# A change to a kernel

A Trainium2 kernel in raw Bass. Each change is traced through the code before it is run; then its result is given, and at the end why.

## The inputs

From the reference program:

~~~python
kernel_name = 'mk_adaln_d1_jaxref_r2_35e9e3'
~~~

The reference program's inputs, by name, type and shape:

~~~text
L0_attn_x: float32 [4, 2048, 512]
L0_attn_Wq: float32 [512, 512]
L0_attn_bq: float32 [512]
L0_attn_Wk: float32 [512, 512]
L0_attn_bk: float32 [512]
L0_attn_Wv: float32 [512, 512]
L0_attn_bv: float32 [512]
L0_attn_Wo: float32 [512, 512]
L0_attn_bo: float32 [512]
L0_ffn_weight: float32 [512, 512]
L0_ffn_bias: float32 [512]
L0_c: float32 [4, 512]
L0_wmod: float32 [512, 3072]
~~~

## The kernel

This version passes the check below. Parts that the changes do not touch are left out, as marked.

~~~python
from contextlib import ExitStack
import concourse.bass as bass
from concourse import mybir
def adaln_block(nc, x, wq, wk, wv, wo, wffn, wmod, c_t, bq_t, bk_t, bv_t, bo, bffn, out):
    f32 = mybir.dt.float32
    f32r = mybir.dt.float32r
    fp8 = mybir.dt.float8e4
    ALU = mybir.AluOpType
    ACT = mybir.ActivationFunctionType
    AX = mybir.AxisListType.X
    P = 128
    NB, S, D = x.shape
    KB = D // P
    TT = 4
    CT = TT * P
    CB = S // CT
    NCH = NB * CB
    BLK = 32
    NBLK = D // BLK
# ... lines 20 to 24 left out
    LN_EXP_SET = "natural_log_exp_and_others"
    GELU_SET = "gelu_apprx_tanh_and_others"
    K_, V_, Q_ = range(3)
# ... lines 28 to 37 left out
    with ctx:
        def sb(name, shape, dt=f32):
            return ctx.enter_context(nc.sbuf_tensor(name, shape, dt))
        def sem(name):
            return ctx.enter_context(nc.semaphore(name))
        w_hi = sb("w_hi", [P, 3, KB, D], f32r)
        w_lo = sb("w_lo", [P, 3, KB, D], f32r)
# ... lines 45 to 52 left out
        u_hi, u_lo = hu_hi[:, 1], hu_lo[:, 1]
        ek = sb("ek", [P, CT])
        eq = sb("eq", [P, CT])
        q_ring = sb("q_ring", [P, CB, KB, CT])
        ltb = sb("ltb", [P, 4, CT])
        lt = ltb[:, 0:2]
        tb = ltb[:, 2:4]
        xb = sb("xb", [P, 2, D])
        h2 = sb("h2", [P, 2, D])
        y8 = sb("y8", [P, 2, D], fp8)
        xd_hi = sb("xd_hi", [P, 2, KB, P], f32r)
        xd_lo = sb("xd_lo", [P, 2, KB, P], f32r)
        ysc = sb("ysc", [P, D])
        rows = sb("rows", [P, 5, D])
        ident = sb("ident", [P, P])
        sel = sb("sel", [64, P], f32r)
        bo_rows = sb("bo_rows", [64, D], f32r)
        sa_hl = sb("sa_hl", [P, KB, 2, NB], f32r)
# ... lines 71 to 90 left out
        na = sb("na", [P, KB])
# ... lines 92 to 95 left out
        amax = sb("amax", [P, TT, NBLK])
        s64 = sb("s64", [P, TT, NBLK])
        r64 = sb("r64", [P, TT, NBLK])
        qkv_ps = [ctx.enter_context(nc.psum_tensor(f"qkv_ps{i}", [P, CT], f32)) for i in range(3)]
        ta_ps = [ctx.enter_context(nc.psum_tensor(f"ta_ps{i}", [P, CT], f32)) for i in range(2)]
        tx_ps = ctx.enter_context(nc.psum_tensor("tx_ps", [P, CT], f32))
# ... lines 102 to 107 stand in the diff
        w_ld = [sem(f"w_ld{i}") for i in range(3)]
        wmod_ld = [sem(f"wmod_ld{i}") for i in range(6)]
        wffn_ld, bo_ld, bf_ld = sem("wffn_ld"), sem("bo_ld"), sem("bf_ld")
        xb_ld = [sem(f"xb_ld{i}") for i in range(2)]
        rows_st = sem("rows_st")
# ... lines 113 to 120 stand in the diff
        sta_ok = sem("sta_ok")
        rsa_ok = sem("rsa_ok")
        xn_ok = sem("xn_ok")
        ca_ok = sem("ca_ok")
        t_done = sem("t_done")
        hhi_ok, hlo_ok = sem("hhi_ok"), sem("hlo_ok")
        mm_done = sem("mm_done")
        ek_e, eq_e = sem("ek_e"), sem("eq_e")
        k_ok, v_ok, q_ok = sem("k_ok"), sem("v_ok"), sem("q_ok")
        kv_s = sem("kv_s")
        x_ok, ln_ok, r0_ok, t_ok, u_ok, uhi_ok = map(
            sem, ("x_ok", "ln_ok", "r0_ok", "t_ok", "u_ok", "uhi_ok"))
        gelu_ok, gg_ok = sem("gelu_ok"), sem("gg_ok")
        stb_ok = sem("stb_ok")
        rsb_ok = sem("rsb_ok")
        qn = sem("qn")
        xd_ok, x2b_ok, xhi_ok = map(sem, ("xd_ok", "x2b_ok", "xhi_ok"))
        START = 1
        r1_ok, ulo_ok, o_done, x2_ok, xt_done, xlo_ok, f_done, y_ok, fin_ok = from_start = [
            sem(s) for s in ("r1_ok", "ulo_ok", "o_done", "x2_ok", "xt_done", "xlo_ok", "f_done", "y_ok", "fin_ok")]
        block = ctx.enter_context(nc.Block())
# ... lines 142 to 148 stand in the diff
        @block.sync
        def _(sp):
            def load_xa(j):
                wait_apart(sp, t_done, KB * (j + 1))
                sp.dma_start(xa[:, :, :], x_v[(j + 1) & (NCH - 1)]).then_inc(xa_ld, 16)
            def load_xb(i, t):
                sp.wait_ge(x2_ok, START + (TT * i + t - 1 if t >= 2 else TT * i))
                sp.dma_start(xb[:, t % 2, :], x_v[i][:, t, :]).then_inc(xb_ld[t % 2], 16)
            def store(i, t, gs):
                sp.wait_ge(fin_ok, START + TT * i + t + 1)
                sp.dma_start(out_v[i][:, t, :], xg[:, gs, t, :]).then_inc(out_st[t], 16)
# ... lines 160 to 192 left out
            with nc.sync.Fori(1, NB) as n:
                load_rows(n - 1)
                with nc.sync.Fori(0, CB) as c:
                    j = n * CB + c
                    i = j - CB
                    load_xa(j)
                    for t in range(TT):
                        load_xb(i, t)
# ... lines 201 to 212 stand in the diff
                load_xb(i + 1, 3)
                store(i, 3, slot(i))
            for t in range(TT):
                store(NCH - 1, t, slot(NCH - 1))
            for t in range(TT):
                sp.wait_ge(out_st[t], 16 * (START + NCH))
        @block.tensor
        def _(pe):
            def product(psum, parts, start=True, stop=True):
                for m, (a, b) in enumerate(parts):
                    last = pe.matmul(psum, a, b, start=start and m == 0, stop=stop and m == len(parts) - 1)
# ... lines 224 to 226 left out
            def transpose_a(j, kb):
# ... lines 228 to 231 left out
                for t in range(TT):
                    last = pe.transpose(ta_ps[kb % 2][:, t * P:(t + 1) * P], xa[:, t, kb * P:(kb + 1) * P], ident[:, :])
                last.then_inc(t_done, 1)
            def qkv(j, fb, which, hs=0):
# ... lines 236 to 238 left out
                for kb in range(KB):
# ... lines 240 to 242 left out
                    last = product(qkv_ps[which][:, :], split3(w_hi[:, which, kb, f], w_lo[:, which, kb, f],
# ... lines 244 to 246 left out
            def attn_out(i, t, banks):
                if t == 0:
                    pe.wait_ge(uhi_ok, KB * (i + 1))
                    pe.wait_ge(ulo_ok, START + KB * (i + 1))
                k = slice(t * P, (t + 1) * P)
                product(banks[t][:, :],
                        [p for kb in range(KB) for p in split3(u_hi[:, kb, k], u_lo[:, kb, k],
                                                               wo_hi[:, kb, :], wo_lo[:, kb, :])]
                        + [(sel[:, :], bo_rows[:, :])]).then_inc(o_done, 1)
            def transpose_x(i, t):
                pe.wait_ge(xd_ok, TT * i + t + 1)
                pe.wait_ge(xlo_ok, START + TT * i + t)
                for kb in range(KB):
                    last = pe.transpose(tx_ps[:, kb * P:(kb + 1) * P], h2[:, t % 2, kb * P:(kb + 1) * P], ident[:, :])
                last.then_inc(xt_done, 1)
# ... lines 262 to 267 left out
            def mod_row(psum, wm):
                for kb in range(KB):
                    last = pe.matmul(psum[0:NB, :], st[:, kb, :], wm[:, kb, :], start=kb == 0, stop=kb == KB - 1)
                return last
            def row_to_columns(m):
                for ob in range(KB):
                    col = (m * KB + ob) * NB
                    last = pe.transpose(tx_ps[:, col:col + NB], h2[0:NB, m, ob * P:(ob + 1) * P], ident[0:NB, 0:NB])
                last.then_inc(col_ok, 1)
# ... lines 277 to 284 stand in the diff
            pe.wait_ge(silu_v, 3)
            pe.wait_ge(wmod_ld[1], 16)
            mod_row(o_ps[0], q_ring[:, 3]).then_inc(casa_ok, 1)
            pe.wait_ge(ident_ok, 2)
            transpose_a(0, 0)
            transpose_a(0, 1)
            pe.wait_ge(casa_cp, 1)
# ... lines 292 to 296 left out
            for fb in range(KB):
                for which in (K_, V_, Q_):
                    if fb == 0:
                        pe.wait_ge(w_hi_ok, which + 1)
                        pe.wait_ge(w_lo_ok, which + 1)
                    if fb == KB - 1 and which == Q_:
                        transpose_a(1, 2)
                        transpose_a(1, 3)
                    qkv(0, fb, which)
                    if fb == 0 and which == K_:
                        pe.wait_ge(casa_cp, 2)
                        row_to_columns(1)
# ... lines 309 to 325 stand in the diff
            pe.wait_ge(row_cp, KB)
            for kb in range(KB):
                if kb == 3:
                    pe.wait_ge(wd_lo_ok, 1)
                for t in range(TT):
                    last = pe.transpose(WD_BANKS[kb][:, t * P:(t + 1) * P], g[:, t, kb * P:(kb + 1) * P], ident[:, :])
                last.then_inc(wd_t, 1)
# ... lines 333 to 347 left out
            with nc.tensor.Fori(1, NB) as n:
                with nc.tensor.Fori(0, CB) as c:
# ... lines 350 to 357 left out
                    def ffn_(t):
                        if t < 2:
                            pe.wait_ge(gelu_ok, TT * i + t + 3)
                        else:
                            pe.wait_ge(y_ok, START + TT * i + t - 1)
                        ffn(i, t)
                    for fb in range(2):
                        for which in (K_, V_, Q_):
                            qkv(j, fb, which)
# ... lines 367 to 378 stand in the diff
                    qkv(j, 3, Q_)
                    transpose_a(j + 1, 0)
                    transpose_a(j + 1, 1)
# ... lines 382 to 384 left out
                    transpose_a(j + 1, 3)
                    ffn_(3)
            pe.wait_ge(k_ok, KB * NCH)
# ... lines 388 to 411 stand in the diff
                act.wait_ge(t_done, KB * j + kb + 1)
                if kb == 0:
                    if free is not None:
                        act.wait_ge(mm_done, free)
                    act.wait_ge(ca_ok, j + 1)
                nc.scalar.activation(hu_hi[:, hs, kb, :], ta_ps[kb % 2][:, :], ACT.Identity,
                                     scale=ca_cur[:, kb:kb + 1]).then_inc(hhi_ok, 1)
            def exp_of(j, fb, which):
# ... lines 420 to 430 left out
                nc.scalar.activation(e[:, :], e[:, :], ACT.Identity, bias=1.0, scale=-1.0).then_inc(done, 1)
            def log_x(i, c, fb):
                act.wait_ge(x_ok, KB * i + fb + 1)
                act.wait_ge(r1_ok, START + (KB * i + fb - 1 if fb else KB * i))
                nc.scalar.activation(lt[:, fb % 2, :], q_ring[:, c, fb, :], ACT.Ln, bias=1.0).then_inc(ln_ok, 1)
# ... lines 436 to 447 stand in the diff
                act.wait_ge(out_st[t], 16 * (START + stored))
                nc.scalar.activation(xg[:, gs, t, :], bank[:, :], ACT.Gelu_apprx_tanh).then_inc(gelu_ok, 1)
            def xd_high(i, t):
                act.wait_ge(xt_done, START + TT * i + t + 1)
                act.wait_ge(f_done, START + (TT * i + t - 1 if t else TT * i))
                nc.scalar.activation(xd_hi[:, t % 2, :, :].rearrange(flat), tx_ps[:, :],
                                     ACT.Identity).then_inc(xhi_ok, 1)
# ... lines 455 to 486 left out
            with nc.scalar.Fori(1, NB) as n:
                act.wait_ge(bcur_ok, n + 1)
                with nc.scalar.Fori(0, CB) as c:
# ... lines 490 to 504 left out
                    exp_of(j, 1, K_)
                    u_high(i, 3, n - 1)
                    exp_of(j, 1, Q_)
                    nc.scalar.preload_act_table_set(GELU_SET)
                    for t in range(TT):
                        gelu(i, t, 1, o_ps[t % 2], i)
                    nc.scalar.preload_act_table_set(LN_EXP_SET)
# ... lines 512 to 519 stand in the diff
                    h_high(j + 1, 1)
# ... lines 521 to 531 stand in the diff
            for fb in range(2):
                first_recip(i, fb)
            u_high(i, 0, NB - 1)
            log_x(i, 0, 2)
            first_recip(i, 2)
            u_high(i, 1, NB - 1)
            log_x(i, 0, 3)
# ... lines 539 to 567 stand in the diff
                wait_apart(pool, sta_ok, 5 * (j + 1))
# ... lines 569 to 577 stand in the diff
                    pool.wait_ge(rows_ld, 16 * (n + 1))
                wait_apart(pool, gelu_ok, TT * i + t + 1)
                nc.gpsimd.tensor_tensor(xg[:, gs, t, :], xg[:, gs, t, :], rows[:, GA, :], ALU.mult).then_inc(gg_ok, 1)
            def rstd_b(i, t):
                s = TT * i + t
                wait_apart(pool, stb_ok, 2 * s + 2)
                nc.gpsimd.tensor_scalar(veb[:, t:t + 1], mvb[:, t, 1:2], LN_EPS, None, ALU.add).then_inc(rsb_ok, 1)
                pool.wait_ge(rsb_ok, 2 * s + 1)
                nc.gpsimd.tensor_tensor(rsb[:, t:t + 1], veb[:, t:t + 1], mhalf[:, 0:1], ALU.pow).then_inc(rsb_ok, 1)
            def dequant(i, t):
                s = TT * i + t
                wait_apart(pool, qn, 6 * s + 6)
                nc.gpsimd.tensor_tensor(h2[:, t % 2, :].rearrange("p (b e) -> p b e", e=BLK),
                                        y8[:, t % 2, :].rearrange("p (b e) -> p b e", e=BLK),
                                        s64[:, t, :].unsqueeze(2).to_broadcast([P, NBLK, BLK]),
                                        ALU.mult).then_inc(xd_ok, 1)
            def add_bias(i, t, gs):
                wait_apart(pool, qn, 6 * (TT * i + t) + 6)
                nc.gpsimd.tensor_tensor(xg[:, gs, t, :], xg[:, gs, t, :], rows[:, GBB, :], ALU.add).then_inc(x2b_ok, 1)
            def final(i, t, gs):
                s = TT * i + t
                pool.wait_ge(y_ok, START + s + 1)
                wait_apart(pool, x2b_ok, s + 1)
                nc.gpsimd.tensor_tensor(xg[:, gs, t, :], xg[:, gs, t, :], ysc[:, :], ALU.add).then_inc(fin_ok, 1)
# ... lines 602 to 611 left out
            rstd_a(0)
            rstd_a(1)
            with nc.gpsimd.Fori(1, CB) as j:
                rstd_a(j + 1)
            with nc.gpsimd.Fori(1, NB) as n:
                with nc.gpsimd.Fori(0, CB) as c:
                    j = n * CB + c
# ... lines 619 to 684 stand in the diff
                dve.wait_ge(xa_ld, 16 * (j + 1))
                for t in range(TT):
                    last = nc.vector.bn_stats(st6a[:, t, :], xa[:, t, :])
                last.then_inc(sta_ok, 1)
# ... lines 689 to 691 left out
            def norm_a(j):
                dve.wait_ge(rsa_ok, 2 * (j + 1))
                dve.wait_ge(sta_ok, 5 * (j + 1))
                for t in range(TT):
                    nc.vector.tensor_scalar(xa[:, t, :], xa[:, t, :], mva[:, t, 0:1], rsa[:, t:t + 1],
                                            ALU.subtract, ALU.mult).then_inc(xn_ok, 1)
# ... lines 698 to 701 left out
            def h_low(j, kb, hs=0):
                dve.wait_ge(hhi_ok, KB * j + kb + 1)
                nc.vector.scalar_tensor_tensor(out=hu_lo[:, hs, kb, :], in0=ta_ps[kb % 2][:, :], scalar=ca_cur[:, kb:kb + 1],
                                               in1=hu_hi[:, hs, kb, :].bitcast(f32), op0=ALU.mult,
                                               op1=ALU.subtract).then_inc(hlo_ok, 1)
            def k_of(j, fb, c):
                dve.wait_ge(ek_e, 3 * (KB * j + fb) + 3)
                nc.vector.scalar_tensor_tensor(out=ek[:, :], in0=qkv_ps[K_][:, :], scalar=b_cur[:, BK1, fb:fb + 1],
                                               in1=ek[:, :], op0=ALU.add, op1=ALU.max,
                                               accum_out=k_acc[:, fb, bass.ds(c, 1)]).then_inc(k_ok, 1)
            def v_of(j, fb, c):
                dve.wait_ge(mm_done, 3 * (KB * j + fb) + 2)
                dve.wait_ge(k_ok, KB * j + fb + 1)
                nc.vector.scalar_tensor_tensor(out=ek[:, :], in0=qkv_ps[V_][:, :], scalar=b_cur[:, BV, fb:fb + 1],
                                               in1=ek[:, :], op0=ALU.add, op1=ALU.mult,
                                               accum_out=kv_acc[:, fb, bass.ds(c, 1)]).then_inc(v_ok, 1)
            def q_of(j, fb, c, i=None):
                dve.wait_ge(eq_e, 3 * (KB * j + fb) + 3)
                if i is not None:
                    dve.wait_ge(u_ok, KB * i + fb + 1)
                nc.vector.scalar_tensor_tensor(out=q_ring[:, c, fb, :], in0=qkv_ps[Q_][:, :],
                                               scalar=b_cur[:, BQ1, fb:fb + 1], in1=eq[:, :],
                                               op0=ALU.add, op1=ALU.max).then_inc(q_ok, 1)
            def batch_sums(n):
# ... lines 726 to 736 left out
                nc.vector.scalar_tensor_tensor(out=na[:, :], in0=kv[:, :], scalar=-1.0, in1=rk[:, :],
                                               op0=ALU.mult, op1=ALU.mult).then_inc(kv_s, 1)
            def x_of(i, c, fb):
# ... lines 740 to 788 stand in the diff
                dve.wait_ge(xhi_ok, TT * i + t + 1)
                nc.vector.tensor_tensor(xd_lo[:, t % 2, :, :].rearrange(flat), tx_ps[:, :],
                                        xd_hi[:, t % 2, :, :].rearrange(flat).bitcast(f32),
                                        ALU.subtract).then_inc(xlo_ok, 1)
            def y_of(i, t):
                dve.wait_ge(f_done, START + TT * i + t + 1)
                dve.wait_ge(fin_ok, START + TT * i + t)
                nc.vector.tensor_tensor(ysc[:, :], o_ps[t % 2][:, :], rows[:, GB, :], ALU.mult).then_inc(y_ok, 1)
# ... lines 797 to 831 left out
            nc.vector.tensor_copy(h2[0:NB, 1, :], o_ps[1][0:NB, :]).then_inc(casa_cp, 1)
            h_low(0, 2)
            h_low(0, 3)
            w_low(1)
            dve.wait_ge(col_ok, 2)
            sa_ps = tx_ps[:, KB * NB:2 * KB * NB].rearrange("p (k n) -> p k n", n=NB)
            nc.vector.tensor_copy(sa_hl[:, :, 0, :], sa_ps).then_inc(sa_ok, 1)
# ... lines 839 to 847 stand in the diff
            dve.wait_ge(bias_cp, 3)
            for m, dst in ((K_, BK), (V_, BV), (Q_, BQ)):
                nc.vector.tensor_tensor(b_all[:, :, dst, :], sum_ps[:, m, 0], b_all[:, :, dst, :], ALU.add).then_inc(bias_cp, 1)
            dve.wait_ge(bias_cp, 6)
            for src, dst in ((BK, BK1), (BQ, BQ1)):
                nc.vector.tensor_scalar(b_all[:, :, dst, :], b_all[:, :, src, :], 1.0, None,
                                        ALU.add).then_inc(bias_cp, 1)
# ... lines 855 to 926 left out
            with nc.vector.Fori(1, NB) as n:
# ... lines 928 to 930 left out
                with nc.vector.Fori(0, CB) as c:
# ... lines 932 to 938 left out
                    u_low(i, 0)
                    newton(i, c, 2)
                    v_of(j, 0, c)
                    u_low(i, 1)
                    newton(i, c, 3)
                    q_of(j, 0, c, i)
                    u_low(i, 2)
# ... lines 946 to 980 stand in the diff
            dve.wait_ge(kv_s, 6 * NB)
            i = NCH - CB
            for fb in range(KB):
                x_of(i, 0, fb)
            newton(i, 0, 0)
            newton(i, 0, 1)
            u_low(i, 0)
            newton(i, 0, 2)
            u_low(i, 1)
            newton(i, 0, 3)
# ... lines 991 to 1036 stand in the diff
           L0_attn_bo, L0_ffn_weight, L0_ffn_bias, L0_c, L0_wmod):
    import numpy as np
    import concourse.bacc as bacc
    from concourse.bass_utils import run_bass_kernel_spmd
# ... lines 1041 to 1056 left out
~~~

## The check

Each version is built for the chip and then run in the instruction-level simulator with its race detector on. The run must end, and the outputs must be finite and agree with the reference within bounds. A version can fail by a data race, a semaphore race, a deadlock, NaN or inf, wrong values, a read of memory that it has not written, or a refusal by the build. The simulator fills memory that was never written with NaN and refuses most reads of bytes that still belong to an earlier tile.

## Change 1, to the kernel above

~~~diff
--- before.py
+++ after.py
@@ -102,6 +102,8 @@
         o_ps = [ctx.enter_context(nc.psum_tensor(f"o_ps{i}", [P, D], f32)) for i in range(2)]
         WD_BANKS = [tx_ps, *o_ps, tx_ps]
         OUT_BANKS = [*qkv_ps, ta_ps[0]]
+        SAW_BANKS = [*o_ps, tx_ps]
+        SAW_ROOM = (h2[:, 0], h2[:, 1], ysc)
         MOD_ROWS = (GA, GB, SB, CB1)
         MOD_ROOM = ((2, q_ring[:, 1]), (5, q_ring[:, 2]), (3, ltb), (4, q_ring[:, 1]))
         c_ld, braw_ld, xa_ld, wo_ld, rows_ld = map(sem, ("c_ld", "braw_ld", "xa_ld", "wo_ld", "rows_ld"))
@@ -113,8 +115,8 @@
         out_st = [sem(f"out_st{i}") for i in range(TT)]
         mhalf_ok, ident_ok, silu_e, silu_v, w_hi_ok, w_lo_ok = map(
             sem, ("mhalf_ok", "ident_ok", "silu_e", "silu_v", "w_hi_ok", "w_lo_ok"))
-        casa_ok, casa_cp, col_ok, ca1_ok, sa_ok, bias_ok, bias_cp, bcur_ok = map(
-            sem, ("casa_ok", "casa_cp", "col_ok", "ca1_ok", "sa_ok", "bias_ok", "bias_cp", "bcur_ok"))
+        casa_ok, casa_cp, col_ok, ca1_ok, sa_ok, saw_ok, saw_cp, bias_ok, bias_cp, bcur_ok = map(
+            sem, ("casa_ok", "casa_cp", "col_ok", "ca1_ok", "sa_ok", "saw_ok", "saw_cp", "bias_ok", "bias_cp", "bcur_ok"))
         row_ok, row_cp, row_st, rows_fin, wd_q, wd_t, wd_hi_ok, wd_lo_ok, wo_hi_ok, wo_lo_ok, bo_hi_ok, bo_lo_ok, sel_ok = map(
             sem, ("row_ok", "row_cp", "row_st", "rows_fin", "wd_q", "wd_t", "wd_hi_ok", "wd_lo_ok", "wo_hi_ok", "wo_lo_ok",
                   "bo_hi_ok", "bo_lo_ok", "sel_ok"))
@@ -142,7 +144,7 @@
         slot = lambda j: j & 1
         flat = "p k t -> p (k t)"
         passed = {e: sem(f"passed_{name}") for name, e in
-                  (("sp", nc.sync), ("pool", nc.gpsimd), ("dve", nc.vector))}
+                  (("sp", nc.sync), ("pool", nc.gpsimd), ("dve", nc.vector), ("act", nc.scalar))}
         def wait_apart(eng, s, value):
             eng.wait_ge(s, value)
             eng.sem_inc(passed[eng], 1)
@@ -201,12 +203,14 @@
                     for t in range(TT):
                         store(i, t, 1)
             load_rows(NB - 1)
-            for t in range(TT):
-                load_xb(NCH - CB, t)
+            load_xb(NCH - CB, 0)
+            load_xb(NCH - CB, 1)
+            load_xb(NCH - CB, 2)
+            load_xb(NCH - CB, 3)
             with nc.sync.Fori(NCH - CB, NCH - 1) as i:
                 load_xb(i + 1, 0)
+                store(i, 0, slot(i))
                 load_xb(i + 1, 1)
-                store(i, 0, slot(i))
                 store(i, 1, slot(i))
                 store(i, 2, slot(i))
                 load_xb(i + 1, 2)
@@ -277,8 +281,6 @@
             def late_row(m):
                 grp, room = MOD_ROOM[m]
                 pe.wait_ge(wmod_ld[grp], 16)
-                if m == 1:
-                    pe.wait_ge(bias_cp, 6)
                 if m >= 2:
                     pe.wait_ge(row_cp, m - 1)
                 mod_row(o_ps[m % 2], room).then_inc(row_ok, 1)
@@ -309,17 +311,23 @@
                 if fb == 0:
                     pe.wait_ge(sa_ok, 2)
                     for which in range(3):
+                        for kb in range(KB):
+                            pe.matmul(SAW_BANKS[which][0:2 * NB, :], sa_hl[:, kb].rearrange("p h n -> p (h n)"),
+                                      w_hi[:, which, kb, :], start=kb == 0, stop=False)
+                            last = pe.matmul(SAW_BANKS[which][0:NB, :], sa_hl[:, kb, 0, :], w_lo[:, which, kb, :],
+                                             start=False, stop=kb == KB - 1)
+                        last.then_inc(saw_ok, 1)
+                    for which in range(3):
+                        pe.wait_ge(saw_cp, which + 1)
                         for ob in range(KB):
-                            f = slice(ob * P, (ob + 1) * P)
                             col = (which * KB + ob) * 2 * NB
-                            for kb in range(KB):
-                                pe.matmul(o_ps[1][:, col:col + 2 * NB], w_hi[:, which, kb, f],
-                                          sa_hl[:, kb].rearrange("p h n -> p (h n)"), start=kb == 0, stop=False)
-                                last = pe.matmul(o_ps[1][:, col:col + NB], w_lo[:, which, kb, f], sa_hl[:, kb, 0, :],
-                                                 start=False, stop=kb == KB - 1)
+                            last = pe.transpose(ta_ps[0][:, col:col + 2 * NB],
+                                                SAW_ROOM[which][0:2 * NB, ob * P:(ob + 1) * P],
+                                                ident[0:2 * NB, 0:2 * NB])
                     last.then_inc(bias_ok, 1)
                 late_row(fb)
                 if fb == KB - 2:
+                    pe.wait_ge(bias_cp, 6)
                     transpose_a(1, 0)
                     transpose_a(1, 1)
             pe.wait_ge(wd_q, 5 * TT)
@@ -367,12 +375,12 @@
                     for t in range(TT):
                         attn(t)
                     qkv(j, 2, K_)
+                    transpose_x(i, 0)
                     qkv(j, 2, V_)
-                    transpose_x(i, 0)
                     qkv(j, 2, Q_)
-                    qkv(j, 3, K_)
                     transpose_x(i, 1)
                     ffn_(0)
+                    qkv(j, 3, K_)
                     ffn_(1)
                     transpose_x(i, 2)
                     qkv(j, 3, V_)
@@ -388,24 +396,36 @@
             pe.wait_ge(v_ok, KB * NCH)
             pe.wait_ge(q_ok, KB * NCH)
             pe.wait_ge(hlo_ok, KB * (NCH + 1))
-            for t in range(TT):
-                attn_out(NCH - CB, t, OUT_BANKS)
+            def out(i, t):
+                if not (isinstance(i, int) and i == NCH - CB):
+                    pe.wait_ge(gelu_ok, TT * (i - 1) + t + 1)
+                attn_out(i, t, OUT_BANKS)
             def back(i, t):
                 pe.wait_ge(y_ok, START + (TT * i + t - 1))
                 ffn(i, t)
+            out(NCH - CB, 0)
+            out(NCH - CB, 1)
+            transpose_x(NCH - CB, 0)
             with nc.tensor.Fori(NCH - CB, NCH - 1) as i:
-                for t in range(3):
-                    transpose_x(i, t)
-                    back(i, t)
+                out(i, 2)
+                back(i, 0)
+                out(i, 3)
+                transpose_x(i, 1)
+                back(i, 1)
+                transpose_x(i, 2)
+                back(i, 2)
+                out(i + 1, 0)
                 transpose_x(i, 3)
-                for t in range(TT):
-                    pe.wait_ge(gelu_ok, TT * i + t + 1)
-                    attn_out(i + 1, t, OUT_BANKS)
-                    if t == 0:
-                        back(i, 3)
-            for t in range(TT):
-                transpose_x(NCH - 1, t)
-                back(NCH - 1, t)
+                out(i + 1, 1)
+                back(i, 3)
+                transpose_x(i + 1, 0)
+            i = NCH - 1
+            out(i, 2)
+            back(i, 0)
+            out(i, 3)
+            for t in range(1, TT):
+                transpose_x(i, t)
+                back(i, t)
         @block.scalar
         def _(act):
             def h_high(j, kb, hs=0, free=None):
@@ -436,12 +456,13 @@
             def first_recip(i, fb):
                 act.wait_ge(ln_ok, KB * i + fb + 1)
                 nc.scalar.activation(lt[:, fb % 2, :], lt[:, fb % 2, :], ACT.Exp, scale=-1.0).then_inc(r0_ok, 1)
-            def u_high(i, fb, n):
-                act.wait_ge(u_ok, KB * i + fb + 1)
+            def u_high(i, fb, n, u=None):
+                u = tb[:, fb % 2, :] if u is None else u
                 if fb == 0:
                     act.wait_ge(o_done, START + TT * i)
                     act.wait_ge(kv_s, 6 * (n + 1))
-                nc.scalar.activation(u_hi[:, fb, :], tb[:, fb % 2, :], ACT.Identity,
+                wait_apart(act, u_ok, KB * i + fb + 1)
+                nc.scalar.activation(u_hi[:, fb, :], u, ACT.Identity,
                                      scale=na[:, fb:fb + 1]).then_inc(uhi_ok, 1)
             def gelu(i, t, gs, bank, stored):
                 act.wait_ge(o_done, START + TT * i + t + 1)
@@ -512,8 +533,8 @@
                     exp_of(j, 2, K_)
                     xd_high(i, 0)
                     exp_of(j, 2, Q_)
+                    xd_high(i, 1)
                     exp_of(j, 3, K_)
-                    xd_high(i, 1)
                     xd_high(i, 2)
                     exp_of(j, 3, Q_)
                     h_high(j + 1, 0, 0, 3 * KB * (j + 1))
@@ -521,11 +542,8 @@
                     xd_high(i, 3)
                     h_high(j + 1, 2)
                     h_high(j + 1, 3)
-            def gelus(i):
-                nc.scalar.preload_act_table_set(GELU_SET)
-                for t in range(TT):
-                    gelu(i, t, slot(i), OUT_BANKS[t], i - 1)
-                nc.scalar.preload_act_table_set(LN_EXP_SET)
+            def gelu_(i, t):
+                gelu(i, t, slot(i), OUT_BANKS[t], i - 1)
             i = NCH - CB
             for fb in range(2):
                 log_x(i, 0, fb)
@@ -539,29 +557,38 @@
             first_recip(i, 3)
             u_high(i, 2, NB - 1)
             u_high(i, 3, NB - 1)
+            nc.scalar.preload_act_table_set(GELU_SET)
             act.wait_ge(t_done, KB * (NCH + 1))
-            gelus(i)
+            gelu_(i, 0)
+            gelu_(i, 1)
             with nc.scalar.Fori(0, CB - 1) as c:
                 i = c + (NCH - CB)
+                gelu_(i, 2)
+                xd_high(i, 0)
+                gelu_(i, 3)
+                nc.scalar.preload_act_table_set(LN_EXP_SET)
                 log_x(i + 1, c + 1, 0)
                 log_x(i + 1, c + 1, 1)
                 first_recip(i + 1, 0)
                 first_recip(i + 1, 1)
-                xd_high(i, 0)
-                u_high(i + 1, 0, NB - 1)
+                xd_high(i, 1)
                 log_x(i + 1, c + 1, 2)
+                log_x(i + 1, c + 1, 3)
                 first_recip(i + 1, 2)
-                xd_high(i, 1)
-                u_high(i + 1, 1, NB - 1)
-                log_x(i + 1, c + 1, 3)
                 first_recip(i + 1, 3)
-                u_high(i + 1, 2, NB - 1)
                 xd_high(i, 2)
-                u_high(i + 1, 3, NB - 1)
+                for fb in range(KB):
+                    u_high(i + 1, fb, NB - 1, q_ring[:, c + 1, fb, :])
+                nc.scalar.preload_act_table_set(GELU_SET)
+                gelu_(i + 1, 0)
                 xd_high(i, 3)
-                gelus(i + 1)
-            for t in range(TT):
-                xd_high(NCH - 1, t)
+                gelu_(i + 1, 1)
+            i = NCH - 1
+            gelu_(i, 2)
+            xd_high(i, 0)
+            gelu_(i, 3)
+            for t in range(1, TT):
+                xd_high(i, t)
         @block.gpsimd
         def _(pool):
             def rstd_a(j):
@@ -569,9 +596,10 @@
                 nc.gpsimd.tensor_scalar(vea[:, :], mva[:, :, 1], LN_EPS, None, ALU.add).then_inc(rsa_ok, 1)
                 pool.wait_ge(rsa_ok, 2 * j + 1)
                 nc.gpsimd.tensor_tensor(rsa[:, :], vea[:, :], mhalf[:, :], ALU.pow).then_inc(rsa_ok, 1)
-            def u_of(i, c, fb):
+            def u_of(i, c, fb, u=None):
+                u = tb[:, fb % 2, :] if u is None else u
                 wait_apart(pool, r1_ok, START + KB * i + fb + 1)
-                nc.gpsimd.tensor_tensor(tb[:, fb % 2, :], q_ring[:, c, fb, :], tb[:, fb % 2, :],
+                nc.gpsimd.tensor_tensor(u, q_ring[:, c, fb, :], tb[:, fb % 2, :],
                                         ALU.mult).then_inc(u_ok, 1)
             def gate(i, t, n, gs):
                 if t == 0:
@@ -619,66 +647,80 @@
                     i = j - CB
                     for fb in range(KB):
                         u_of(i, c, fb)
+                    rstd_a(j + 1)
                     gate(i, 0, n - 1, 1)
+                    gate(i, 1, n - 1, 1)
                     rstd_b(i, 0)
-                    gate(i, 1, n - 1, 1)
+                    gate(i, 2, n - 1, 1)
                     rstd_b(i, 1)
-                    gate(i, 2, n - 1, 1)
+                    gate(i, 3, n - 1, 1)
                     dequant(i, 0)
                     rstd_b(i, 2)
-                    gate(i, 3, n - 1, 1)
+                    add_bias(i, 0, 1)
                     dequant(i, 1)
-                    add_bias(i, 0, 1)
                     rstd_b(i, 3)
                     add_bias(i, 1, 1)
+                    final(i, 0, 1)
                     dequant(i, 2)
                     add_bias(i, 2, 1)
+                    final(i, 1, 1)
                     dequant(i, 3)
-                    final(i, 0, 1)
-                    rstd_a(j + 1)
                     add_bias(i, 3, 1)
-                    final(i, 1, 1)
                     final(i, 2, 1)
                     final(i, 3, 1)
             i = NCH - CB
             for fb in range(KB):
                 u_of(i, 0, fb)
-            def gates(i):
-                gate(i, 0, NB - 1, slot(i))
-                gate(i, 1, NB - 1, slot(i))
-                rstd_b(i, 0)
-                gate(i, 2, NB - 1, slot(i))
-                rstd_b(i, 1)
-                gate(i, 3, NB - 1, slot(i))
-                rstd_b(i, 2)
-                rstd_b(i, 3)
-            gates(i)
+            def gate_(i, t):
+                gate(i, t, NB - 1, slot(i))
+            gate_(i, 0)
+            gate_(i, 1)
+            rstd_b(i, 0)
+            dequant(i, 0)
+            rstd_b(i, 1)
             with nc.gpsimd.Fori(0, CB - 1) as c:
                 i = c + (NCH - CB)
                 gs = slot(i)
-                dequant(i, 0)
-                u_of(i + 1, c + 1, 0)
+                gate_(i, 2)
+                add_bias(i, 0, gs)
+                rstd_b(i, 2)
+                gate_(i, 3)
                 dequant(i, 1)
-                u_of(i + 1, c + 1, 1)
-                add_bias(i, 0, gs)
-                u_of(i + 1, c + 1, 2)
+                final(i, 0, gs)
+                rstd_b(i, 3)
+                add_bias(i, 1, gs)
                 dequant(i, 2)
-                u_of(i + 1, c + 1, 3)
-                add_bias(i, 1, gs)
-                dequant(i, 3)
-                final(i, 0, gs)
+                for fb in range(2):
+                    u_of(i + 1, c + 1, fb, q_ring[:, c + 1, fb, :])
                 add_bias(i, 2, gs)
                 final(i, 1, gs)
+                for fb in range(2, KB):
+                    u_of(i + 1, c + 1, fb, q_ring[:, c + 1, fb, :])
+                final(i, 2, gs)
+                dequant(i, 3)
+                gate_(i + 1, 0)
                 add_bias(i, 3, gs)
-                final(i, 2, gs)
+                rstd_b(i + 1, 0)
+                gate_(i + 1, 1)
+                dequant(i + 1, 0)
+                rstd_b(i + 1, 1)
                 final(i, 3, gs)
-                gates(i + 1)
             i, gs = NCH - 1, slot(NCH - 1)
-            for t in range(TT):
-                dequant(i, t)
-                add_bias(i, t, gs)
-            for t in range(TT):
-                final(i, t, gs)
+            gate_(i, 2)
+            add_bias(i, 0, gs)
+            rstd_b(i, 2)
+            gate_(i, 3)
+            dequant(i, 1)
+            final(i, 0, gs)
+            rstd_b(i, 3)
+            add_bias(i, 1, gs)
+            dequant(i, 2)
+            add_bias(i, 2, gs)
+            final(i, 1, gs)
+            dequant(i, 3)
+            add_bias(i, 3, gs)
+            final(i, 2, gs)
+            final(i, 3, gs)
         @block.vector
         def _(dve):
             def stats_a(j):
@@ -740,49 +782,63 @@
                 dve.wait_ge(q_ok, KB * i + fb + 1)
                 nc.vector.tensor_scalar(q_ring[:, c, fb, :], q_ring[:, c, fb, :], kse[:, fb:fb + 1], X_CAP,
                                         ALU.mult, ALU.min).then_inc(x_ok, 1)
+            def newton_a(i, c, fb, freed):
+                dve.wait_ge(r0_ok, KB * i + fb + 1)
+                dve.wait_ge(*freed)
+                nc.vector.scalar_tensor_tensor(out=tb[:, fb % 2, :], in0=q_ring[:, c, fb, :], scalar=1.0,
+                                               in1=lt[:, fb % 2, :], op0=ALU.add, op1=ALU.mult).then_inc(t_ok, 1)
+            def newton_b(i, fb):
+                dve.wait_ge(t_ok, KB * i + fb + 1)
+                nc.vector.scalar_tensor_tensor(out=tb[:, fb % 2, :], in0=tb[:, fb % 2, :], scalar=2.0,
+                                               in1=lt[:, fb % 2, :], op0=ALU.subtract, op1=ALU.mult).then_inc(r1_ok, 1)
             def newton(i, c, fb):
                 s = KB * i + fb
-                dve.wait_ge(r0_ok, s + 1)
-                dve.wait_ge(ulo_ok, START + (s - 1 if fb else s))
-                nc.vector.scalar_tensor_tensor(out=tb[:, fb % 2, :], in0=q_ring[:, c, fb, :], scalar=1.0,
-                                               in1=lt[:, fb % 2, :], op0=ALU.add, op1=ALU.mult).then_inc(t_ok, 1)
-                dve.wait_ge(t_ok, s + 1)
-                nc.vector.scalar_tensor_tensor(out=tb[:, fb % 2, :], in0=tb[:, fb % 2, :], scalar=2.0,
-                                               in1=lt[:, fb % 2, :], op0=ALU.subtract, op1=ALU.mult).then_inc(r1_ok, 1)
-            def u_low(i, fb):
+                newton_a(i, c, fb, (ulo_ok, START + (s - 1 if fb else s)))
+                newton_b(i, fb)
+            def u_low(i, fb, u=None):
+                u = tb[:, fb % 2, :] if u is None else u
                 dve.wait_ge(uhi_ok, KB * i + fb + 1)
-                nc.vector.scalar_tensor_tensor(out=u_lo[:, fb, :], in0=tb[:, fb % 2, :], scalar=na[:, fb:fb + 1],
+                nc.vector.scalar_tensor_tensor(out=u_lo[:, fb, :], in0=u, scalar=na[:, fb:fb + 1],
                                                in1=u_hi[:, fb, :].bitcast(f32), op0=ALU.mult,
                                                op1=ALU.subtract).then_inc(ulo_ok, 1)
-            def x2_of(i, t, gs):
-                s = TT * i + t
-                dve.wait_ge(gg_ok, s + 1)
+            def x2_add(i, t, gs=1):
+                dve.wait_ge(gg_ok, TT * i + t + 1)
                 dve.wait_ge(xb_ld[t % 2], 32 * i + 16 * (t // 2 + 1))
                 nc.vector.tensor_tensor(xg[:, gs, t, :], xg[:, gs, t, :], xb[:, t % 2, :], ALU.add).then_inc(x2_ok, 1)
-                wait_apart(dve, x2_ok, START + s + 1)
+            def x2_stats(i, t, gs=1):
+                wait_apart(dve, x2_ok, START + TT * i + t + 1)
                 nc.vector.bn_stats(st6b[:, t, :], xg[:, gs, t, :]).then_inc(stb_ok, 1)
-                wait_apart(dve, stb_ok, 2 * s + 1)
+            def x2_aggr(i, t):
+                wait_apart(dve, stb_ok, 2 * (TT * i + t) + 1)
                 nc.vector.bn_aggr(mvb[:, t, :], st6b[:, t, :]).then_inc(stb_ok, 1)
-            def quantise(i, t, gs):
+            def h_blocks(t):
+                return h2[:, t % 2, :].rearrange("p (b e) -> p b e", e=BLK)
+            def q_centre(i, t, gs=1):
                 s = TT * i + t
                 dve.wait_ge(stb_ok, 2 * s + 2)
                 dve.wait_ge(xt_done, START + (s - 1 if t else s))
                 nc.vector.scalar_tensor_tensor(out=h2[:, t % 2, :], in0=xg[:, gs, t, :], scalar=mvb[:, t, 0:1],
                                                in1=rows[:, CB1, :], op0=ALU.subtract, op1=ALU.mult).then_inc(qn, 1)
+            def q_adaln(i, t):
+                s = TT * i + t
                 dve.wait_ge(rsb_ok, 2 * s + 2)
                 dve.wait_ge(qn, 6 * s + 1)
                 nc.vector.scalar_tensor_tensor(out=h2[:, t % 2, :], in0=h2[:, t % 2, :], scalar=rsb[:, t:t + 1],
                                                in1=rows[:, SB, :], op0=ALU.mult, op1=ALU.add).then_inc(qn, 1)
-                dve.wait_ge(qn, 6 * s + 2)
-                hb = h2[:, t % 2, :].rearrange("p (b e) -> p b e", e=BLK)
-                nc.vector.tensor_reduce(amax[:, t, :], hb, AX, ALU.max, apply_absolute_value=True).then_inc(qn, 1)
-                dve.wait_ge(qn, 6 * s + 3)
+            def q_amax(i, t):
+                dve.wait_ge(qn, 6 * (TT * i + t) + 2)
+                nc.vector.tensor_reduce(amax[:, t, :], h_blocks(t), AX, ALU.max,
+                                        apply_absolute_value=True).then_inc(qn, 1)
+            def q_scale(i, t):
+                dve.wait_ge(qn, 6 * (TT * i + t) + 3)
                 nc.vector.tensor_scalar(s64[:, t, :], amax[:, t, :], AMAX_TO_S64, S64_MIN, ALU.mult,
                                         ALU.max).then_inc(qn, 1)
-                dve.wait_ge(qn, 6 * s + 4)
+            def q_recip(i, t):
+                dve.wait_ge(qn, 6 * (TT * i + t) + 4)
                 nc.vector.reciprocal(r64[:, t, :], s64[:, t, :]).then_inc(qn, 1)
-                wait_apart(dve, qn, 6 * s + 5)
-                nc.vector.tensor_tensor(y8[:, t % 2, :].rearrange("p (b e) -> p b e", e=BLK), hb,
+            def q_grid(i, t):
+                wait_apart(dve, qn, 6 * (TT * i + t) + 5)
+                nc.vector.tensor_tensor(y8[:, t % 2, :].rearrange("p (b e) -> p b e", e=BLK), h_blocks(t),
                                         r64[:, t, :].unsqueeze(2).to_broadcast([P, NBLK, BLK]), ALU.mult,
                                         saturate=False).then_inc(qn, 1)
             def xd_low(i, t):
@@ -839,9 +895,12 @@
             dve.wait_ge(sa_ok, 1)
             nc.vector.tensor_tensor(sa_hl[:, :, 1, :], sa_ps, sa_hl[:, :, 0, :].bitcast(f32), ALU.subtract).then_inc(sa_ok, 1)
             w_low(2)
+            for which in range(3):
+                dve.wait_ge(saw_ok, which + 1)
+                nc.vector.tensor_copy(SAW_ROOM[which][0:2 * NB, :], SAW_BANKS[which][0:2 * NB, :]).then_inc(saw_cp, 1)
             dve.wait_ge(bias_ok, 1)
             dve.wait_ge(braw_ld, 48)
-            sum_ps = o_ps[1][:, 0:3 * KB * 2 * NB].rearrange("p (w k h n) -> p w h n k", w=3, k=KB, h=2)
+            sum_ps = ta_ps[0][:, 0:3 * KB * 2 * NB].rearrange("p (w k h n) -> p w h n k", w=3, k=KB, h=2)
             for m, dst in ((K_, BK), (V_, BV), (Q_, BQ)):
                 nc.vector.tensor_tensor(b_all[:, :, dst, :], sum_ps[:, m, 1], b_raw[:, m, :].unsqueeze(1).to_broadcast([P, NB, KB]),
                                         ALU.add).then_inc(bias_cp, 1)
@@ -946,35 +1005,63 @@
                     k_of(j, 1, c)
                     u_low(i, 3)
                     v_of(j, 1, c)
-                    q_of(j, 1, c, i)
-                    dve.wait_ge(rows_ld, 16 * n)
-                    x2_of(i, 0, 1)
-                    x2_of(i, 1, 1)
-                    quantise(i, 0, 1)
-                    x2_of(i, 2, 1)
-                    quantise(i, 1, 1)
-                    k_of(j, 2, c)
-                    x2_of(i, 3, 1)
-                    v_of(j, 2, c)
-                    xd_low(i, 0)
-                    q_of(j, 2, c, i)
-                    quantise(i, 2, 1)
-                    k_of(j, 3, c)
-                    xd_low(i, 1)
-                    quantise(i, 3, 1)
-                    y_of(i, 0)
                     stats_a(j + 1)
                     ca_now(j + 1)
+                    q_of(j, 1, c, i)
+                    norm_a(j + 1)
+                    dve.wait_ge(rows_ld, 16 * n)
+                    x2_add(i, 0)
+                    x2_stats(i, 0)
+                    x2_aggr(i, 0)
+                    q_centre(i, 0)
+                    x2_add(i, 1)
+                    q_adaln(i, 0)
+                    x2_stats(i, 1)
+                    q_amax(i, 0)
+                    x2_aggr(i, 1)
+                    q_scale(i, 0)
+                    q_recip(i, 0)
+                    x2_add(i, 2)
+                    q_grid(i, 0)
+                    x2_stats(i, 2)
+                    q_centre(i, 1)
+                    x2_aggr(i, 2)
+                    k_of(j, 2, c)
+                    q_adaln(i, 1)
+                    x2_add(i, 3)
+                    q_amax(i, 1)
+                    x2_stats(i, 3)
+                    q_scale(i, 1)
+                    v_of(j, 2, c)
+                    q_recip(i, 1)
+                    xd_low(i, 0)
+                    q_grid(i, 1)
+                    x2_aggr(i, 3)
+                    q_centre(i, 2)
+                    q_of(j, 2, c, i)
+                    q_adaln(i, 2)
+                    xd_low(i, 1)
+                    q_amax(i, 2)
+                    y_of(i, 0)
+                    q_scale(i, 2)
+                    k_of(j, 3, c)
+                    q_recip(i, 2)
+                    q_grid(i, 2)
+                    q_centre(i, 3)
+                    q_adaln(i, 3)
                     y_of(i, 1)
+                    q_amax(i, 3)
+                    v_of(j, 3, c)
+                    q_scale(i, 3)
                     xd_low(i, 2)
-                    v_of(j, 3, c)
-                    norm_a(j + 1)
+                    q_recip(i, 3)
                     q_of(j, 3, c, i)
+                    q_grid(i, 3)
                     h_low(j + 1, 0)
                     h_low(j + 1, 1)
                     xd_low(i, 3)
+                    h_low(j + 1, 2)
                     y_of(i, 2)
-                    h_low(j + 1, 2)
                     h_low(j + 1, 3)
                     y_of(i, 3)
             batch_sums(NB - 1)
@@ -991,46 +1078,107 @@
             u_low(i, 2)
             u_low(i, 3)
             dve.wait_ge(rows_ld, 16 * NB)
-            for t in range(TT):
-                x2_of(i, t, slot(i))
+            def x2_whole(i, t):
+                x2_add(i, t, slot(i))
+                x2_stats(i, t, slot(i))
+                x2_aggr(i, t)
+            def quantise(i, t):
+                q_centre(i, t, slot(i))
+                q_adaln(i, t)
+                q_amax(i, t)
+                q_scale(i, t)
+                q_recip(i, t)
+                q_grid(i, t)
+            def newton_a_(m, c, fb):
+                newton_a(m, c, fb, (u_ok, KB * m + fb - 1) if fb >= 2 else (u_ok, KB * m))
+            x2_whole(i, 0)
+            quantise(i, 0)
+            x2_whole(i, 1)
             with nc.vector.Fori(0, CB - 1) as c:
                 i = c + (NCH - CB)
-                gs = slot(i)
-                quantise(i, 0, gs)
-                for fb in range(KB):
-                    x_of(i + 1, c + 1, fb)
-                newton(i + 1, c + 1, 0)
-                quantise(i, 1, gs)
-                newton(i + 1, c + 1, 1)
+                m, cm, gs = i + 1, c + 1, slot(i)
+                q_centre(i, 1, gs)
                 xd_low(i, 0)
-                u_low(i + 1, 0)
-                newton(i + 1, c + 1, 2)
+                x2_add(i, 2, gs)
+                q_adaln(i, 1)
+                x2_stats(i, 2, gs)
+                q_amax(i, 1)
+                x_of(m, cm, 0)
+                q_scale(i, 1)
+                x2_aggr(i, 2)
+                q_recip(i, 1)
+                x_of(m, cm, 1)
+                q_grid(i, 1)
+                x_of(m, cm, 2)
+                x_of(m, cm, 3)
+                y_of(i, 0)
+                q_centre(i, 2, gs)
+                x2_add(i, 3, gs)
+                q_adaln(i, 2)
+                x2_stats(i, 3, gs)
+                q_amax(i, 2)
                 xd_low(i, 1)
-                quantise(i, 2, gs)
-                y_of(i, 0)
-                u_low(i + 1, 1)
-                newton(i + 1, c + 1, 3)
-                u_low(i + 1, 2)
-                quantise(i, 3, gs)
+                q_scale(i, 2)
+                x2_aggr(i, 3)
+                q_recip(i, 2)
+                newton_a_(m, cm, 0)
+                q_grid(i, 2)
+                newton_b(m, 0)
+                newton_a_(m, cm, 1)
                 y_of(i, 1)
+                newton_b(m, 1)
+                q_centre(i, 3, gs)
+                newton_a_(m, cm, 2)
                 xd_low(i, 2)
-                u_low(i + 1, 3)
+                newton_b(m, 2)
+                newton_a_(m, cm, 3)
+                q_adaln(i, 3)
+                newton_b(m, 3)
+                u_low(m, 0, q_ring[:, cm, 0, :])
+                u_low(m, 1, q_ring[:, cm, 1, :])
+                q_amax(i, 3)
+                u_low(m, 2, q_ring[:, cm, 2, :])
+                q_scale(i, 3)
+                u_low(m, 3, q_ring[:, cm, 3, :])
+                q_recip(i, 3)
+                y_of(i, 2)
+                q_grid(i, 3)
+                x2_whole(m, 0)
                 xd_low(i, 3)
-                y_of(i, 2)
+                quantise(m, 0)
+                x2_whole(m, 1)
                 y_of(i, 3)
-                for t in range(TT):
-                    x2_of(i + 1, t, slot(i + 1))
             i, gs = NCH - 1, slot(NCH - 1)
-            quantise(i, 0, gs)
-            quantise(i, 1, gs)
+            q_centre(i, 1, gs)
             xd_low(i, 0)
-            quantise(i, 2, gs)
+            x2_add(i, 2, gs)
+            q_adaln(i, 1)
+            x2_stats(i, 2, gs)
+            q_amax(i, 1)
+            x2_aggr(i, 2)
+            q_scale(i, 1)
+            q_recip(i, 1)
+            q_grid(i, 1)
+            y_of(i, 0)
+            q_centre(i, 2, gs)
+            x2_add(i, 3, gs)
+            q_adaln(i, 2)
+            x2_stats(i, 3, gs)
+            q_amax(i, 2)
             xd_low(i, 1)
-            y_of(i, 0)
-            quantise(i, 3, gs)
+            q_scale(i, 2)
+            x2_aggr(i, 3)
+            q_recip(i, 2)
+            q_grid(i, 2)
+            q_centre(i, 3, gs)
             y_of(i, 1)
+            q_adaln(i, 3)
             xd_low(i, 2)
+            q_amax(i, 3)
+            q_scale(i, 3)
             y_of(i, 2)
+            q_recip(i, 3)
+            q_grid(i, 3)
             xd_low(i, 3)
             y_of(i, 3)
 def kernel(L0_attn_x, L0_attn_Wq, L0_attn_bq, L0_attn_Wk, L0_attn_bk, L0_attn_Wv, L0_attn_bv, L0_attn_Wo,
~~~

### Trace

1. Hunks in order.
   - Names: `SAW_BANKS` (o_ps[0], o_ps[1], tx_ps), `SAW_ROOM` (h2[:,0], h2[:,1], ysc), semaphores `saw_ok`, `saw_cp`, and a `passed` entry for ScalarE.
   - SP tail: `store(i, 0)` moves ahead of `load_xb(i + 1, 1)`.
   - PE setup: bias product runs with sa_hl stationary, then is transposed into ta_ps[0]; `bias_cp` wait moves to fb == KB-2.
   - PE main loop and tail: transpose_x, ffn, attn_out reordered; `out` waits on gelu_ok.
   - ScalarE: `u_high` gains `u` and an apart wait; xd_high, gelu, log_x and table loads reordered.
   - Pool: `u_of` may write q_ring in place; rstd_a, gate, dequant, final reordered.
   - DVE: SAW copies; sum_ps in ta_ps[0]; newton, x2_of, quantise split and interleaved; stats_a and norm_a earlier.

2. Setup layout. `sa_hl[:, kb]` as (h n) gives output rows 0:NB = hi and NB:2NB = lo. The second matmul adds hi times w_lo onto rows 0:NB with start=False, after the start matmul set the bits of those columns; the Trainium skill's PSUM page says a flagless matmul adds where the bit is set. Later kb add correctly. Each block transposes to columns col + h*NB + n, with col=(which*KB+ob)*2*NB. `sum_ps` reads "(w k h n)", the same order, with all 128 partitions written. The layout closes.

3. Are the three SAW banks free? PE waits `sa_ok` 2, whose increments follow both DVE reads of `sa_ps` in tx_ps. o_ps[0] and o_ps[1] were copied out by casa_cp 1 and 2, both waited. late_row(0) and late_row(1) reuse o_ps only after PE has waited saw_cp 1..3. Is ta_ps[0] free for the transposes? Its last holder was block (0,2), read by h_low(0,2); the fb=0 products consume hu_lo of every kb, so that read precedes them (the wait itself is in left-out lines 240 to 242). The next writer, transpose_a(1,0), follows `pe.wait_ge(bias_cp, 6)`, and all six sum_ps reads are those increments.

4. Who writes SAW_ROOM before the transposes? DVE's `tensor_copy` into rows 0:2*NB, ordered by saw_cp which+1. The earlier h2 readers, row_to_columns(0) and (1), end before col_ok 2, which DVE waited. Other setup users of h2 or ysc are in left-out lines and remain open. Cycle? DVE does w_low(2) before the copies, and PE needs w_lo_ok 3 before the SAW matmuls: forward order only.

5. Main loop, stats. DVE: v_of(j,1), stats_a(j+1), ca_now, q_of(j,1), norm_a(j+1), which waits rsa_ok 2(j+2). Pool supplies it after u_of 0..3, before any gate. u_of(3) needs newton 3, earlier on DVE. stats_a needs load_xa(j), first in SP's iteration and gated by t_done KB*(j+1), met at the end of the previous PE iteration. Old xa readers are covered by that count. No cycle.

6. Main loop, quantising. Does interleaving break the qn thresholds? q_grid(i,0) precedes q_centre(i,1), and likewise for 1→2 and 2→3, so six counts belong to each s. stb_ok alternates stats, aggr for t=0..3, so `2*s+1` and `2*s+2` hold. In-place h2 steps each wait on the previous count. y8[0] is rewritten by q_grid(i,2), after q_centre waited xt_done START+TT*i+1, hence after dequant(i,0).

7. Main loop, deadlock walk.
   - PE tx0 needs dequant(i,0): Pool needs gates 0..3 and rstd_b 0,1, whose DVE inputs (aggr1, q_grid0) come before k_of(j,2).
   - v_of(2) needs V after tx0; xd_low(0) needs xd_high(0), which sits before exp(2,Q).
   - tx1 needs dequant1 (q_grid1) and xd_low(0), both before q_of(j,2)'s successor xd_low(1). ffn_(0) precedes qkv(3,K); y_of(0) precedes k_of(3).
   - y_of(1) needs final(i,0): Pool does it after add_bias1, before dequant2.
   - tx2 needs dequant2 from q_grid2, before v_of(3). dequant3 follows final(i,1), which needs y_of(1), before q_grid3. xd_high(2) follows exp(3,K), then exp(3,Q) and q_of(3).
   The chain runs forward. PE lines 382 to 384 are left out.

8. Tail entry, i=NCH-CB. PE: out 0, out 1, tx0. DVE: x2_whole 0, quantise 0, x2_whole 1. Pool: gates 0, 1, rstd_b0, dequant0, rstd_b1. ScalarE waits t_done KB*(NCH+1), then gelu 0, 1. Inside Fori, out(i,2) waits gelu_ok TT*(i-1)+3, met by the main loop.

9. Tail trip, m=i+1. Can log_x(m,3) block ScalarE before xd_high(2)? It needs r1_ok START+KB*m+2, newton_b(m,1), after y_of(i,1). y_of(i,1) needs back(i,1), which needs xd_high(1), ahead of log 2 and 3. newton_a(m,2) needs first_recip(m,2), after log 3, and u_ok KB*m+1: Pool's u_of(m,0) follows dequant2, whose q_grid2 is done. u_high(m,0) needs o_done START+TT*m, met by out(i,3). u_of(m,2..3) follow final(i,1), needing y_of(1), done.

10. Trip end. out(m,0) follows back2; gelu(m,0) follows u_high. gate(m,0) follows final2 (y_of 2) and dequant3 (q_grid3), both before x2_whole(m,0). tx3 comes before out(m,1), giving xd_high3, gelu(m,1), gate(m,1). SP's load_xb(m,1) needs only final(i,0) extra. final3 needs y_of(3), after x2_whole(m,1). No cycle; a middle trip has the same counts, and the last block drops the m work. It enters with the gelu set active, and its two gelus use it.

11. Is u in q_ring safe? u_of overwrites q_ring[c+1,fb] after r1_ok. Earlier readers: log_x on ScalarE completes before ln_ok→r0_ok→newton; newton_a precedes newton_b on DVE. u_high waits u_ok; u_low waits uhi_ok, so it is ordered too. q_ring slots are distinct by c.

12. tb and lt reuse. newton_a(m,2) overwrites tb[0] after u_of(m,0) read it (u_ok KB*m+1); fb=3 waits KB*m+2. fb 0 and 1 wait KB*m. At the first trip tb held u(i,2) and u(i,3), also read by u_high and u_low; DVE had waited uhi_ok for the u_high reads, and x2_add's gg_ok wait covers the u_low reads through ulo_ok, o_done and gelu_ok.

13. Banks and xg. ffn t=0 waits y_ok START+TT*i-1, the read of ffn(i-1,2) in o_ps[0]. OUT_BANKS[t] waits gelu(i-1,t). tx_ps waits xlo_ok. gelu waits out_st for chunk i-2. add_bias waits q_grid, after q_centre's read; final waits x2b_ok and y_ok. Pool stays in SBUF, and each DVE operation has at most one PSUM input.

14. Weighing. No certain fault was met. The riskiest new access is the in-place write of q_ring by `u_of` with tb freed early; `newton_a_`'s `(u_ok, KB * m + fb - 1)` and `wait_apart(act, u_ok, ...)` close it. The residue is setup use of h2 and ysc in unprinted lines. The forecast is a pass.

Verdict before the run: it passes the check (chance of passing: 83 in 100).

### Result

The version passed the check.

## Why change 1 passed

A near version failed with a data race:

~~~text
RaceCondition: Single-core race (core 0)
READ(h2) without proper synchronization with prior op WRITE(h2) which is Pool instruction #42, but this READ is only synchronized with Pool instructions through #37.
Prior Instruction I-2528 :  PL TensorTensor out=[dt.float32@h2_set:[[1024, 128], [1, 512]]] in=[dt.float8e4@y8_set:[[1024, 128], [1, 512]], dt.float32@s64_set+32:[[64, 128], [1, 16], [0, 32]]] op=AluOpType.mult  update:S[xd_ok]++1
Current Instruction I-3706 : DVE TensorTensor out=[dt.float8e4@y8_set:[[1024, 128], [1, 512]]] in=[dt.float32@h2_set:[[1024, 128], [1, 512]], dt.float32@r64_set+32:[[64, 128], [1, 16], [0, 32]]] op=AluOpType.mult  update:S[qn]++1
~~~

From that version to this one:

~~~diff
--- before.py
+++ after.py
@@ -1045,8 +1045,8 @@
                     y_of(i, 0)
                     q_scale(i, 2)
+                    k_of(j, 3, c)
+                    q_recip(i, 2)
+                    q_grid(i, 2)
                     q_centre(i, 3)
-                    q_recip(i, 2)
-                    k_of(j, 3, c)
-                    q_grid(i, 2)
                     q_adaln(i, 3)
                     y_of(i, 1)
~~~

The fragile place is the `qn` count shared by all quantising steps. `dequant(i, 2)` on Pool waits `6 * s + 6`, which means "`q_grid(i, 2)` is done" only if exactly six increments belong to each s, in order. In the main loop `q_grid(i, 2)` stands before `q_centre(i, 3)`, so its increment is the sixth.

The near version put `q_centre(i, 3)` between `q_scale(i, 2)` and `q_recip(i, 2)`. The counts then run: `q_scale` 6s+4, `q_centre(i, 3)` 6s+5, `q_recip` 6s+6, `q_grid` 6s+7. The wait for 6s+6 is met by `q_recip`, with `k_of(j, 3, c)` still ahead of the grid step. Pool may then write `h2[:, 0]` while `q_grid(i, 2)` has yet to read it.

The message names that pair. The Pool write multiplies `y8` by `s64_set+32` and increments `xd_ok`, so it is `dequant`; the DVE read uses `r64_set+32` and writes `y8`, so it is `q_grid`. Offset 32 is 2 times 16 blocks, so t = 2. By the same count `q_grid`'s own wait for 6s+5 would be met by `q_centre(i, 3)`, not by `q_recip`, and `dequant` could read `y8` too early.

The rule comes from the code's thresholds; the message confirms the unordered pair.

On a chip. No chip run of this version is shown, and a pass in the simulator leaves that open.

The trace in hindsight. The forecast was right. Step 6 decided it: "six counts belong to each s" is exactly the property that the near version broke, and the printed main-loop order confirms it for 0→1, 1→2 and 2→3. The tail order also keeps six per s, but the trace did not recount it there. Step 14 ranked the in-place `q_ring` write as riskiest, while the near run shows `qn` to be at least as fragile. Steps 3, 4 and 7 rested partly on left-out lines: the `hu_lo` wait, setup users of `h2` and `ysc`, and the PE lines late in the iteration. The pass settles those doubts for the simulator only.

To carry over. When steps of several tiles that share one counting semaphore are interleaved, list the increments in issue order and check that each threshold is still reached by the step it is meant to stand for, on the waiting engine too.
